# A change to a kernel

A Trainium2 kernel in raw Bass. Each change is traced through the code before it is run; then its result is given, and at the end why.

## The inputs

From the reference program:

~~~python
kernel_name = 'mk_flamingo_gated_d2_seqx_r8_9ca47d'
~~~

The reference program's inputs, by name, type and shape:

~~~text
x: float32 [16, 256, 128]
ctx_768: float32 [16, 1601, 96]
mask_BxS_bf1: bool [16, 256]
mask_BxS2_bf1: bool [16, 1601]
g_xattn: float32 [2]
g_ffn: float32 [2]
L0_xattn_Wq: float32 [128, 128]
L0_xattn_Wk: float32 [96, 128]
L0_xattn_Wv: float32 [96, 128]
L0_xattn_W_film_in: float32 [128, 256]
L0_xattn_b_film_in: float32 [256]
L0_xattn_W_film_out: float32 [128, 256]
L0_xattn_b_film_out: float32 [256]
L0_xattn_g_norm_in: float32 [128]
L0_xattn_b_norm_in: float32 [128]
L0_xattn_g_norm_out: float32 [128]
L0_xattn_b_norm_out: float32 [128]
L0_xattn_g_ffn: float32 [128]
L0_xattn_b_ffn: float32 [128]
L0_xattn_W1: float32 [128, 512]
L0_xattn_b1: float32 [512]
L0_xattn_W2: float32 [512, 128]
L0_xattn_b2: float32 [128]
L0_xattn_log_dt: float32 [128]
L0_xattn_A_re: float32 [128, 64]
L0_xattn_A_im: float32 [128, 64]
L0_xattn_C_re: float32 [128, 64]
L0_xattn_C_im: float32 [128, 64]
L0_xattn_D_skip: float32 [128]
L0_xattn_mod_gate: float32 []
L0_ffn_wg: float32 [128, 8]
L0_ffn_W: float32 [8, 128, 128]
L0_ffn_b: float32 [8, 128]
L1_xattn_w_q: float32 [128, 128]
L1_xattn_b_q: float32 [128]
L1_xattn_w_k: float32 [96, 128]
L1_xattn_b_k: float32 [128]
L1_xattn_w_v: float32 [96, 128]
L1_xattn_b_v: float32 [128]
L1_xattn_w_o: float32 [128, 128]
L1_xattn_b_o: float32 [128]
L1_ffn_Wg: float32 [128, 8]
L1_ffn_bg: float32 [8]
L1_ffn_W1: float32 [8, 128, 512]
L1_ffn_b1: float32 [8, 512]
L1_ffn_W2: float32 [8, 512, 128]
L1_ffn_b2: float32 [8, 128]
~~~

## The kernel

This version passes the check below. Parts that the changes do not touch are left out, as marked.

~~~python
from contextlib import ExitStack
import numpy as np
import concourse.bass as bass
from concourse import mybir
F32 = mybir.dt.float32
BF16 = mybir.dt.bfloat16
U8 = mybir.dt.uint8
U32 = mybir.dt.uint32
I32 = mybir.dt.int32
ALU = mybir.AluOpType
ACT = mybir.ActivationFunctionType
AX = mybir.AxisListType
P = 128
B, S, D = 16, 256, 128
T = B * S // P
QT = S // P
NK, C = 1601, 96
KT = -(-NK // P)
TAIL = NK - (KT - 1) * P
H0, DH0, TOPK = 4, 32, 32
NST, L = 64, S
H1, DH1 = 16, 8
E = 8
CAP = B * S // E
HID = 4 * D
SLOTS = T + E - 1
# ... lines 27 to 32 stand in the diff
NG = T // GT
PICK = 46
PIECES = [(c, min(PICK, NK - c)) for c in range(0, NK, PICK)]
CHUNKS = [(c, min(512, NK - c)) for c in range(0, NK, 512)]
def kn(kt):
    return P if kt < KT - 1 else TAIL
def over(ap, n):
    return ap.unsqueeze(2).to_broadcast([ap.shape[0], ap.shape[1], n])
def rows(ap, n):
    return ap.unsqueeze(1).to_broadcast([ap.shape[0], n, ap.shape[1]])
class Steps:
    def __init__(self, eng, sem):
        self.eng, self.sem, self.n = eng, sem, 0
    def add(self, ins):
        ins.then_inc(self.sem, 1)
        self.n += 1
        return ins
    def after(self):
        if self.n:
            self.eng.wait_ge(self.sem, self.n)
    def link(self, ins):
        self.add(ins)
        self.after()
        return ins
    def restart(self):
        self.after()
        self.eng.sem_clear(self.sem)
        self.n = 0
def setup_phase(nc, a, k):
    with ExitStack() as ctx:
        def sb(name, shape, dt=F32):
            return ctx.enter_context(nc.sbuf_tensor(name, shape, dt))
        sems = []
        def sem(name):
            sems.append(ctx.enter_context(nc.semaphore(name)))
            return sems[-1]
# ... lines 69 to 74 left out
        par = sb("par", [P, 4, D])
# ... lines 76 to 89 left out
        m8 = sb("m8", [B, NK], U8)
        mf = sb("mf", [B, NK])
# ... lines 92 to 100 left out
        X, X0, XF, ident = k.X, k.X0, k.XF, k.ident
# ... lines 102 to 114 left out
        def _(sp):
# ... lines 116 to 123 left out
            sp.dma_start(X[:, :, :], a["x"].rearrange("b (h p) d -> p (b h) d", p=P)).then_inc(in_x, 16)
# ... lines 125 to 141 left out
        def _(pool):
# ... lines 143 to 149 left out
            pool.dma_start(dskip[:, :], a["L0_xattn_D_skip"].unsqueeze(1)).then_inc(in_row, 16)
            for i, name in enumerate(("in", "out")):
                pool.dma_start(k.WVF[C:C + 1, 2 * D * i:2 * D * i + 2 * D],
                               a["L0_xattn_b_film_" + name].unsqueeze(0)).then_inc(in_row, 16)
# ... lines 154 to 171 left out
            pool.dma_start(k.wv1[C + 1:C + 2, :], a["L1_xattn_b_v"].unsqueeze(0)).then_inc(in_row, 16)
# ... lines 173 to 176 left out
        def _(pe):
# ... lines 178 to 207 left out
        def _(act):
# ... lines 209 to 222 left out
            nc.scalar.activation(k.TG[:, :], gates[:, :], ACT.Tanh).then_inc(dt_done, 1)
# ... lines 224 to 227 left out
            for n in range(2):
                act.wait_ge(centred, n + 1)
                nc.scalar.activation(sq[:, :, :], XF[:, :, :], ACT.Square).then_inc(squared, 1)
# ... lines 231 to 240 left out
        def _(dve):
# ... lines 242 to 349 left out
        with nc.Block() as clearing:
            @clearing.gpsimd
            def _(pool):
                for used in sems:
                    pool.sem_clear(used)
def attention0_phase(nc, a, k):
    NS = QT * H0
    with ExitStack() as ctx:
        def sb(name, shape, dt=F32):
            return ctx.enter_context(nc.sbuf_tensor(name, shape, dt))
        k.used = []
        def sem(name):
            k.used.append(ctx.enter_context(nc.semaphore(name)))
            return k.used[-1]
# ... lines 364 to 370 left out
        pr = [firsts[i // 2 % 2] if i % 2 == 0 else sb(f"prs{i}", [P, NK]) for i in range(NS)]
# ... lines 372 to 391 left out
        X0, XF, ident = k.X0, k.XF, k.ident
        ctx_in = [sem(f"ctx_in{i}") for i in range(2)]
        ready, xn_ready = sem("ready"), sem("xn_ready")
# ... lines 395 to 401 left out
        general_step, slot_begun, pool_passed = sem("general_step"), sem("slot_begun"), sem("pool_passed")
# ... lines 403 to 436 left out
        def _(sp):
            def load(b, par, after):
                if after is not None:
                    sp.wait_ge(misc_ready, after)
                n = a["ctx_768"]
                sp.dma_start(ctxn[par][:, 0:KT - 1, :],
                             n[bass.ds(b, 1), 0:(KT - 1) * P, :].rearrange("o (n p) d -> p (o n) d", p=P)
                             ).then_inc(ctx_in[par], 16)
                sp.dma_start(ctxn[par][0:TAIL, KT - 1, :],
                             n[bass.ds(b, 1), (KT - 1) * P:NK, :].rearrange("o p d -> (o p) d")
                             ).then_inc(ctx_in[par], 16)
                sp.dma_start(ctxT[par][C:C + 1, :], k.maskrow[bass.ds(b, 1), :]).then_inc(ctx_in[par], 16)
# ... lines 449 to 456 left out
            sp.wait_ge(ready, 1)
# ... lines 458 to 462 left out
        def _(pool):
# ... lines 464 to 473 left out
            pool.sem_inc(ready, 1)
# ... lines 475 to 477 left out
            def cut_of(s, j):
                pool.wait_ge(thr_ready, j + 1)
                pool.sem_inc(pool_passed, 1)
# ... lines 481 to 485 left out
            def below32_of(s, j):
                if not isinstance(j, int) or j >= 2:
                    pool.wait_ge(sides_ready, j - 1)
                pool.sem_inc(pool_passed, 1)
# ... lines 490 to 493 left out
            def keep_of(s, j):
                pool.wait_ge(below_ready, j + 1)
                g.tensor_tensor(pr[s][:, :], sc[s % 4][:, :], pr[s][:, :], ALU.subtract).then_inc(kept_ready, 1)
            def make_diag(b, s, n, turned):
# ... lines 498 to 500 left out
                pool.sem_inc(pool_passed, 1)
# ... lines 502 to 539 left out
        def _(pe):
# ... lines 541 to 544 left out
            def turn_ctx(m, par, g, n, visit):
                if g == 0:
                    pe.wait_ge(ctx_in[par], 48 * visit)
# ... lines 548 to 558 left out
            def queries(m, g, n, x_job):
# ... lines 560 to 565 left out
            def keys(m, par, g, n):
# ... lines 567 to 614 left out
            pe.wait_ge(ready, 1)
# ... lines 616 to 665 left out
        def _(act):
# ... lines 667 to 671 left out
            def x_out(m, n):
                act.wait_ge(misc_ready, n + 1)
                s_.copy(xT[:, :], m[:, 0:S]).then_inc(misc_out, 1)
# ... lines 675 to 677 left out
            def keys_out(m, b, g, n):
# ... lines 679 to 705 left out
            def scores_out_of(s, j):
# ... lines 707 to 710 left out
                s_.copy(sc[s % 4][:, :], scores[:, 0:NK]).then_inc(scores_out, 1)
# ... lines 712 to 786 left out
        def _(dve):
# ... lines 788 to 825 left out
                    def link(ins):
                        st.add(ins)
                        done = st.n
                        for _ in range(2):
                            next(ahead, None)
                        dve.wait_ge(dve_step, done)
# ... lines 832 to 865 left out
def conv_phase(nc, a, k):
# ... lines 867 to 871 left out
    with ExitStack() as ctx:
        def sb(name, shape, dt=F32):
            return ctx.enter_context(nc.sbuf_tensor(name, shape, dt))
        def sem(name):
            return ctx.enter_context(nc.semaphore(name))
# ... lines 877 to 886 left out
        flipped, flip_out, blank_ready, pool_passed = sem("flipped"), sem("flip_out"), sem("cv_blank"), sem("xc_passed")
        kf_in, keys_split, keys_saved, split_step = sem("kf_in"), sem("keys_split"), sem("keys_saved"), sem("split_step")
        XF, Y, ident, flip = k.XF, k.Y, k.ident, k.flip
# ... lines 890 to 894 left out
        def _(sp):
# ... lines 896 to 902 left out
            for b in range(EARLY):
                sp.wait_ge(keys_split, b + 1)
                for n in range(3):
                    sp.dma_start(k.keys[b, n], kparts[b][n][:, :]).then_inc(keys_saved, 16)
            sp.wait_ge(keys_saved, 48 * EARLY)
        @block.gpsimd
        def _(pool):
            for c in range(CHUNKS_C):
# ... lines 911 to 914 left out
                nc.gpsimd.tensor_copy(xc[c % 2][:, :, :, :], by_channel(XF, c)).then_inc(xc_ready, 1)
# ... lines 916 to 918 left out
        def _(pe):
# ... lines 920 to 959 left out
        def _(act):
            for g in range(NG):
                act.wait_ge(flipped, g + 1)
                nc.scalar.copy(group(XF, g).rearrange("p j d -> p (j d)"), tp[g % 2][:, 0:GT * D]).then_inc(flip_out, 1)
# ... lines 964 to 969 left out
        def _(dve):
# ... lines 971 to 974 left out
            st.after()
# ... lines 976 to 983 left out
            for c in range(CHUNKS_C):
# ... lines 985 to 987 left out
                v.tensor_copy(by_channel(Y, c), tp[c % 2][:, :].rearrange("p (h d b) -> p h d b", h=QT, d=CH)[:, :, :, 0:B]
# ... lines 989 to 991 left out
def middle_phase(nc, a, k):
    LAST_PRIOR = (T - 1).bit_length() % 2
    with ExitStack() as ctx:
        def sb(name, shape, dt=F32):
            return ctx.enter_context(nc.sbuf_tensor(name, shape, dt))
        def sem(name):
            return ctx.enter_context(nc.semaphore(name))
        X, X0, Y, FO, ident = k.X, k.X0, k.Y, k.FO, k.ident
# ... lines 1000 to 1009 left out
        identb = sb("m_identb", [P, P], BF16)
        before, all1 = sb("m_before", [P, P], BF16), sb("m_all1", [P, P], BF16)
# ... lines 1012 to 1015 left out
        prior = [sb(f"m_prior{i}", [P, T, E], BF16) for i in range(2)]
# ... lines 1017 to 1020 left out
        hq = [sb(f"hq{i}", [P, GT, D]) for i in range(2)]
        hTq = [sb(f"hTq{i}", [P, GT * P]) for i in range(2)]
# ... lines 1023 to 1028 stand in the diff
                self.mv = [sb(f"{name}_mv{i}", [P, GT, 2]) for i in range(2)]
                self.var = [sb(f"{name}_var{i}", [P, GT]) for i in range(2)]
                self.rstd = [sb(f"{name}_rstd{i}", [P, GT]) for i in range(2)]
                self.shift = [sb(f"{name}_shift{i}", [P, GT]) for i in range(2)]
                self.var_ready, self.rstd_ready = sem(name + "_var_ready"), sem(name + "_rstd_ready")
            def sums(self, dve, st, src, g):
# ... lines 1035 to 1037 left out
                st.after()
                for j in range(GT):
                    st.add(v.bn_aggr(self.mv[g % 2][:, j, :], self.stats[:, j, :]))
                st.after()
                st.link(v.tensor_scalar(self.var[g % 2][:, :], self.mv[g % 2][:, :, 1], EPS, None, ALU.add))
                dve.sem_inc(self.var_ready, 1)
            def scale(self, pool, st, g, with_shift):
                g_, i = nc.gpsimd, g % 2
                pool.wait_ge(self.var_ready, g + 1)
                st.link(g_.tensor_tensor(self.rstd[i][:, :], self.var[i][:, :], k.mhalf[:, 0:GT], ALU.pow))
                if with_shift:
                    st.link(g_.tensor_scalar(self.shift[i][:, :], self.mv[i][:, :, 0], -1.0, 0.0, ALU.mult, ALU.add))
                    st.link(g_.tensor_tensor(self.shift[i][:, :], self.shift[i][:, :], self.rstd[i][:, :], ALU.mult))
# ... lines 1051 to 1057 left out
        bank = [ctx.enter_context(nc.psum_tensor(f"bank{i}", [P, 512], F32)) for i in range(8)]
# ... lines 1059 to 1061 left out
        mb, eT, kt, ob, tpq, qp = bank[0:2], bank[2:4], bank[4], bank[5], bank[6], bank[7]
        w_in, rows_in, w_ready, fold_ready = sem("f_w_in"), sem("rows_in"), sem("f_w_ready"), sem("fold_ready")
        film_in = [sem(f"film_in{i}") for i in range(2)]
        x_ready, hn_ready, tp_ready, hT_ready, hid_ready, gelu_done, out_ready, out_read = (
            sem(n) for n in ("x_ready", "hn_ready", "tp_ready", "hT_ready", "hid_ready", "gelu_done", "out_ready", "out_read"))
# ... lines 1067 to 1071 left out
            sem("m_" + n) for n in ("kt_ready", "kT_ready", "mb_ready", "he_ready", "ex_done", "eT_ready", "oT_ready",
                                    "ob_ready", "x_done"))
        hq_ready, tpq_ready, hTq_ready, qp_ready, qf_ready, parts_ready = (
# ... lines 1075 to 1080 stand in the diff
            for name, t in (("g_ffn", gcol), ("b_ffn", bcol)):
                sp.dma_start(t[:, :], a["L0_xattn_" + name].unsqueeze(1)).then_inc(w_in, 16)
            for g in range(NG):
                if g >= 2:
                    sp.wait_ge(x_ready, g - 1)
                sp.dma_start(group(FO, g), k.film_out[g * GT:(g + 1) * GT].rearrange("t p d -> p t d")
                             ).then_inc(film_in[g % 2], 16)
# ... lines 1088 to 1093 stand in the diff
            for g in range(NG):
                sp.wait_ge(parts_ready, g + 1)
# ... lines 1096 to 1104 stand in the diff
            st = Steps(pool, pool_step)
            def constants():
                st.link(g_.memset(all1[:, :], 1.0))
                st.link(g_.affine_select(out=before[:, :], in_=all1[:, :], compare_op=ALU.is_gt, fill=0.0, base=0,
                                         pattern=[[1, P]], channel_multiplier=-1))
                st.link(g_.iota(rank[:, :], [[-1, E]], base=E, channel_multiplier=0, allow_small_or_imprecise_dtypes=True))
                st.link(g_.memset(identb[:, :], 0.0))
                st.link(g_.affine_select(out=identb[:, :], in_=identb[:, :], compare_op=ALU.not_equal, fill=1.0, base=0,
                                         pattern=[[-1, P]], channel_multiplier=1))
                st.link(g_.memset(sel[:, :, :], 0.0))
# ... lines 1115 to 1120 stand in the diff
            for i in range(NG + 2):
                if 2 <= i:
                    n_out.scale(pool, st, i - 2, True)
# ... lines 1124 to 1132 left out
        def _(dve):
            v = nc.vector
            st = Steps(dve, dve_step)
            def rows_in_of(g):
                x, f = xt[g % 3], group(FO, g)
                dve.wait_ge(film_in[g % 2], 16 * (g // 2 + 1))
                st.link(v.tensor_tensor(x[:, :, :], group(Y, g), f[:, :, 0:D], ALU.mult))
                st.link(v.tensor_tensor(x[:, :, :], x[:, :, :], f[:, :, D:2 * D], ALU.add))
                st.link(v.tensor_tensor(x[:, :, :], x[:, :, :], group(X0, g), ALU.add))
                dve.sem_inc(x_ready, 1)
# ... lines 1143 to 1149 left out
            def onto_stream(g):
                o = on[g % 2]
                dve.wait_ge(on_ready, GT * (g + 1))
                st.link(v.tensor_tensor(o[:, :, :], o[:, :, :], rows(rowsb["g_norm_out"][:, :], GT), ALU.mult))
                st.link(v.tensor_tensor(o[:, :, :], o[:, :, :], rows(rowsb["b_norm_out"][:, :], GT), ALU.add))
                st.link(v.tensor_tensor(group(X, g), group(X, g), o[:, :, :], ALU.add))
                dve.sem_inc(on_read, 1)
                n_m.sums(dve, st, group(X, g), g)
            def mixture_rows(g):
# ... lines 1159 to 1161 left out
                for j in range(GT):
                    st.add(v.tensor_scalar(hm[g % 2][:, j, :], X[:, g * GT + j, :], n_m.mv[g % 2][:, j, 0:1],
                                           n_m.rstd[g % 2][:, j:j + 1], ALU.subtract, ALU.mult))
                st.after()
# ... lines 1166 to 1171 left out
            for i in range(NG + 3):
# ... lines 1173 to 1178 left out
                if i == 1:
                    dve.wait_ge(rows_in, 32)
                    for n in ("g_norm_out", "b_norm_out"):
                        st.link(v.tensor_scalar(rowsb[n][:, :], rowsb[n][:, :], k.TG[:, 0:1], None, ALU.mult))
# ... lines 1183 to 1186 left out
            st.link(v.tensor_reduce(mx[:, :], lg, AX.X, ALU.max))
# ... lines 1188 to 1190 left out
            st.link(v.tensor_tensor(pri[:, :, :], pri[:, :, :], rows(rank[:, :], T), ALU.mult))
            st.link(v.tensor_reduce(mx[:, :], pri[:, :, :], AX.X, ALU.max))
# ... lines 1193 to 1227 left out
            def split(g):
                dve.wait_ge(qf_ready, g + 1)
                if g >= 2:
                    dve.wait_ge(saved[g % 2], 48 * (g // 2))
# ... lines 1232 to 1245 left out
        def _(pe):
# ... lines 1247 to 1318 left out
            for i in range(NG + 1):
# ... lines 1320 to 1334 left out
                if 1 <= i:
# ... lines 1336 to 1338 left out
                    t.matmul(qp[:, :], k.wq1[:, :], hTq[(i - 1) % 2][:, :], start=True, stop=True).then_inc(qp_ready, 1)
        @block.scalar
        def _(act):
# ... lines 1342 to 1372 left out
            for i in range(NG + 1):
                if 1 <= i:
# ... lines 1375 to 1380 left out
                    n_q.apply(act, hq[(i - 1) % 2], group(X, i - 1), i - 1, hq_ready)
# ... lines 1382 to 1385 left out
                if 1 <= i:
                    act.wait_ge(qp_ready, i)
                    if i >= 3:
                        act.wait_ge(parts_ready, i - 2)
# ... lines 1390 to 1398 stand in the diff
    MJ = 4 * QT * 2
    SB = 3
    LAG = 2
    WIN = NK // 4 + 1
    with ExitStack() as ctx:
        def sb(name, shape, dt=F32):
# ... lines 1405 to 1416 stand in the diff
        mparts = sb("mparts", [P, QT, 3, 2, H1 // 2], BF16)
        identb = sb("identb", [P, P], BF16)
        mT = sb("mT", [3 * H1, QT, P], BF16)
        ot = [sb(f"ot{i}", [P, S]) for i in range(HG)]
        rd = sb("rd", [P, QT * H1])
        ao = sb("ao", [P, QT, D])
        aoT = sb("aoT", [P, S])
        wps = [ctx.enter_context(nc.psum_tensor(f"wps{i}", [P, 1024], F32)) for i in range(2)]
# ... lines 1425 to 1437 stand in the diff
        class Part:
            def nothing(*_):
# ... lines 1440 to 1443 left out
        START = HG * MJ + 2 + MJ
        PER = HG * MJ + 2 + 3
        def base(b):
            if isinstance(b, int) and b == 0:
                return START
            return START + PER * b - 3 - (MJ if isinstance(b, int) and b == B - 1 else 0)
        def job_slot(b, par, n):
            return (n + (0 if isinstance(b, int) and b == 0 else 1 + par) + START) % 2
        def walk(eng, do):
# ... lines 1453 to 1459 left out
            def batch(b, par, visits, first, follow):
                count[0] = 0
                for g in range(HG):
                    mg = (g + 1) % HG
                    ahead = 1 if g < HG - 1 else 2
                    beside = follow >= ahead
                    if g == HG - 1 and follow >= 1:
                        do.split_maxima(b + 1)
                    for kt in range(KT):
                        do.scores(b, par, g, kt, first)
                        for n in range(MJ * kt // KT, MJ * (kt + 1) // KT if beside else 0):
                            job(do.maxima, b, par, b + ahead, (par + ahead) % 2, visits[ahead], *job_args(mg, n), n == 0)
                        if kt >= LAG:
                            do.values(b, par, g, kt - LAG, first)
                        elif g:
                            do.values(b, par, g - 1, KT - LAG + kt, first)
                        elif not first:
                            do.values(b - 1, 1 - par, HG - 1, KT - LAG + kt, False)
                        if kt == LAG - 1 and g:
                            do.group_end(b, g - 1)
                        if kt == LAG - 1 and not g and not first:
                            do.group_end(b - 1, HG - 1)
                        if not g and not first:
# ... lines 1483 to 1488 left out
                        if g == HG - 1 and follow >= 1 and kt in (5, 6):
                            job(do.guard, b, par, b + 1, kt - 5)
                do.batch_end()
            for g in range(HG + 1):
                for n in range(MJ):
                    if g == HG and n == MJ // 2:
                        do.split_maxima(0)
                    num = g * MJ + n
                    do.maxima(g // HG, g // HG, 1, *job_args(g % HG, n), n == 0, num, wps[num % 2])
            for q in range(2):
                num = (HG + 1) * MJ + q
# ... lines 1500 to 1508 left out
            for kt in range(KT - LAG, KT):
                do.values(B - 1, 1, HG - 1, kt, False)
            do.group_end(B - 1, HG - 1)
            end = base(B - 1) + count[0]
            for n, part in enumerate((do.result, do.turn, do.output)):
                part(B - 1, end + n, wps[(job_slot(B - 1, 1, count[0]) + n) % 2])
        @block.gpsimd
        def _(pool):
            g_ = nc.gpsimd
            st = Steps(pool, pool_step)
            st.link(g_.memset(identb[:, :], 0.0))
# ... lines 1520 to 1531 stand in the diff
                pool.wait_ge(vn_in, 16 * (b + 1))
                if not isinstance(b, int) or b >= 2:
                    pool.wait_ge(pv_done, KT * HG * (b - 1))
                pool.sem_inc(pool_passed, 1)
                for kt in range(KT):
                    st.add(g_.tensor_copy(va[par][0:kn(kt), kt, :, 0:DH1],
                                          vn[0:kn(kt), kt, :].rearrange("p (h d) -> p h d", d=DH1)))
                st.restart()
                pool.sem_inc(va_ready, 1)
            def split_keys(b):
                n_ = b - 2
                if not (isinstance(b, int) and b == 2):
                    pool.wait_ge(k.keys_out, 48 * n_)
                pool.dma_start(kfb[:, :], k.keysf[bass.ds(b, 1), :, :].rearrange("o p c -> (o p) c")
                               ).then_inc(k.kf_back, 16)
                pool.wait_ge(k.kf_back, 16 * (n_ + 1))
                pool.sem_inc(pool_passed, 1)
                for n in range(3):
                    st.link(g_.tensor_copy(kpb[n][:, :], kfb[:, :]))
                    pool.dma_start(k.keys[bass.ds(b, 1), n, :, :].rearrange("o p c -> (o p) c"), kpb[n][:, :]
                                   ).then_inc(k.keys_out, 16)
                    if n < 2:
                        st.link(g_.tensor_tensor(kfb[:, :], kfb[:, :], kpb[n][:, :], ALU.subtract))
# ... lines 1555 to 1560 stand in the diff
                spread_values(2 * i, 0)
                split_keys(2 * i + 2)
                spread_values(2 * i + 1, 1)
                split_keys(2 * i + 3)
            spread_values(B - 2, 0)
            spread_values(B - 1, 1)
            pool.wait_ge(k.keys_out, 48 * (B - 2))
        @block.sync
# ... lines 1569 to 1580 stand in the diff
                    qb = qall[odd, :, :, pr, bass.ds(b * S, S)]
                    for i, (qp, kp) in enumerate(PAIRS):
                        r = slice(ROWS * odd + DH1 * i, ROWS * odd + DH1 * (i + 1))
                        sp.dma_start(ks[par][r, pr, :], kb[kp]).then_inc(kq_in[par][g], 16)
                        sp.dma_start(qs[par][r, 4 * g + odd:4 * g + 4:2, :], qb[qp]).then_inc(kq_in[par][g], 16)
            def load_values(b, started):
                if started:
                    sp.wait_ge(va_ready, b)
                sp.dma_start(vn[:, :, :].rearrange("p n d -> p (n d)"),
                             k.values[bass.ds(b, 1), :, :].rearrange("o p c -> (o p) c")).then_inc(vn_in, 16)
            def guard(b, par, started):
# ... lines 1592 to 1595 left out
                sp.wait_ge(mT_saved, 16 * (b + 1))
                src = k.guards[par].rearrange("(n o h) c -> o n h c", n=3, o=2)
                for odd in range(2):
# ... lines 1599 to 1617 stand in the diff
                batch(2 * i + 2, 0)
            batch(B - 3, 1)
            guard(B - 1, 1, True)
            sp.wait_ge(guard_in, 32 * B)
        @block.tensor
        def _(pe):
            t = nc.tensor
            do = Part()
            def work(job):
# ... lines 1627 to 1634 stand in the diff
                    ins = t.matmul(buf[:, 512 * odd:512 * odd + WIN], qs[par][r, h + odd, q * P:q * P + P],
                                   ks[par][r, h // 2, (WIN - 1) * c:(WIN - 1) * c + WIN], start=True, stop=True)
                ins.then_inc(work_ready, 1)
            def guard(b, q, job, buf):
                pe.wait_ge(mparts_ready, b + 1)
                work(job)
                pe.sem_inc(pe_passed, 1)
                t.transpose(buf[0:3 * H1, 0:P // 2].bitcast(BF16), mparts[:, q, :, :, :].rearrange("p n o h -> p (n o h)"),
                            identb[:, :]).then_inc(work_ready, 1)
            def scores(b, par, g, kt, first):
                if g == 0 and kt == 0:
                    pe.wait_ge(guard_in, 32 * (b + 1))
                for i in range(2):
                    for odd in range(2):
                        u = 2 * kt + odd
                        if i == 0 and not (first and g == 0 and u < SB):
                            pe.wait_ge(p_ready, UNITS * HG * b + UNITS * g + u
                                       - (1 if g == 0 and u < UNITS * HG % SB else SB - 1))
                        r = slice(ROWS * odd, ROWS * odd + GUARD + 3)
                        h = 4 * g + odd + 2 * i
                        ins = t.matmul(sps[(UNITS * g + u) % SB][0:kn(kt), i, :],
                                       ks[par][r, h // 2, kt * P:kt * P + kn(kt)], qs[par][r, h, :], start=True, stop=True)
                        if i == 1:
                            ins.then_inc(s_ready, 1)
            def values(b, par, g, kt, first):
                if g == 0 and kt == 0:
# ... lines 1661 to 1669 stand in the diff
            def result(b, job, buf):
                pe.wait_ge(ops_read, HG * b + HG)
                work(job)
                for q in range(QT):
                    for g in range(HG):
# ... lines 1675 to 1694 left out
        def _(act):
            do = Part()
            def scores(b, par, g, kt, first):
                for u in (2 * kt, 2 * kt + 1):
                    act.wait_ge(s_ready, UNITS * HG * b + UNITS * g + u + 1)
                    if not (first and UNITS * g + u < 8):
                        act.wait_ge(pv_done, KT * HG * b + (UNITS * g + u) // 2 - 3)
                    rows_ = kn(kt)
                    nc.scalar.activation(pb[(UNITS * g + u) % 8][0:rows_, :, :], sps[(UNITS * g + u) % SB][0:rows_, :, :],
                                         ACT.Exp).then_inc(p_ready, 1)
            def group_end(b, g):
                act.wait_ge(pv_done, KT * (HG * b + g + 1))
                nc.scalar.copy(ot[g][:, :], ops[:, 0:S]).then_inc(ops_read, 1)
            do.scores, do.group_end = scores, group_end
            walk(act, do)
        @block.vector
        def _(dve):
# ... lines 1712 to 1722 stand in the diff
                v.tensor_reduce(mx4[:, q, h:h + 2, c], both, AX.X, ALU.max).then_inc(work_read, 1)
                maxima.last = job
            def split_maxima(b):
                dve.wait_ge(work_read, maxima.last + 1)
                st.link(v.tensor_reduce(mneg[:, :, :], mx4[:, :, :, :], AX.X, ALU.max, negate=True))
# ... lines 1728 to 1731 left out
                        st.link(v.tensor_tensor(rest, rest, mparts[:, :, n, :, :], ALU.subtract))
                dve.sem_inc(mparts_ready, 1)
            def guard(b, q, job, buf):
# ... lines 1735 to 1740 stand in the diff
            def result(b, job, buf):
                dve.wait_ge(work_ready, job + 1)
                r = buf[:, :].rearrange("p (n w) -> p n w", w=VW)
                st.link(v.reciprocal(rd[:, :], r[:, :, DH1]))
                o = ao[:, :, :].rearrange("p q (h d) -> p (q h) d", d=DH1)
                st.link(v.tensor_tensor(o, r[:, :, 0:DH1], over(rd[:, :], DH1), ALU.mult))
                dve.sem_inc(work_read, 1)
                dve.sem_inc(ao_ready, 1)
            def turn(b, job, buf):
                dve.wait_ge(work_ready, job + 1)
                st.link(v.tensor_copy(aoT[:, :], buf[:, 0:S]))
                dve.sem_inc(work_read, 1)
                dve.sem_inc(aoT_ready, 1)
            def output(b, job, buf):
                dve.wait_ge(work_ready, job + 1)
                x = X[:, bass.ds(QT * b, QT), :].rearrange("p q d -> p (q d)")
                st.link(v.scalar_tensor_tensor(out=x, in0=buf[:, 0:QT * D], scalar=k.TG[:, 1:2], in1=x, op0=ALU.mult,
# ... lines 1758 to 1761 left out
            do.batch_end = st.restart
            walk(dve, do)
def mixture1_phase(nc, a, k):
    XB, OB = 8, 4
    with ExitStack() as ctx:
        def sb(name, shape, dt=F32):
            return ctx.enter_context(nc.sbuf_tensor(name, shape, dt))
        def sem(name):
            return ctx.enter_context(nc.semaphore(name))
        def ps(name, shape=(P, 512)):
            return ctx.enter_context(nc.psum_tensor(name, list(shape), F32))
# ... lines 1773 to 1782 left out
        R = sb("e_rows", [P, T, ROW])
# ... lines 1784 to 1790 left out
        before, all1 = sb("e_before", [P, P], BF16), sb("e_all1", [P, P], BF16)
# ... lines 1792 to 1794 left out
        tiles, ends, base = sb("e_tiles", [P, E]), sb("e_ends", [P, E]), sb("e_base", [P, E])
# ... lines 1796 to 1809 left out
        X, ident = k.X, k.ident
# ... lines 1811 to 1829 left out
        def _(sp):
# ... lines 1831 to 1850 left out
        def _(pool):
            g_ = nc.gpsimd
# ... lines 1853 to 1866 left out
            for g in range(NG):
                st.add(g_.tensor_copy(R[:, GT * g:GT * g + GT, D:2 * D], X[:, GT * g:GT * g + GT, :]))
                if g == NG // 2:
                    pool.wait_ge(var_ready, 1)
                    g_.tensor_tensor(rstd[:, :], var[:, :], k.mhalf[:, 0:T], ALU.pow).then_inc(rstd_ready, 1)
# ... lines 1872 to 1896 left out
        def _(dve):
# ... lines 1898 to 1967 left out
        def _(pe):
# ... lines 1969 to 2003 left out
            def first(s, e):
# ... lines 2005 to 2043 left out
        def _(act):
# ... lines 2045 to 2066 left out
def flamingo_kernel(nc, a, out):
    with ExitStack() as ctx:
        k = Kept()
        ctx.enter_context(nc.allow_non_contiguous_dma(reason="hidden biases, a few KB, laid out by channel"))
        def sb(name, shape, dt=F32):
            return ctx.enter_context(nc.sbuf_tensor(name, shape, dt))
# ... lines 2073 to 2076 left out
        k.kf_back, k.keys_out = ctx.enter_context(nc.semaphore("kf_back")), ctx.enter_context(nc.semaphore("keys_out"))
        k.X = sb("X", [P, T, D])
# ... lines 2079 to 2081 left out
        k.TG = sb("TG", [P, 4])
        k.wq1, k.wo1 = sb("wq1", [P, D]), sb("wo1", [P, D])
        k.bq1, k.bo1 = sb("bq1", [P, 1]), sb("bo1", [P, D])
        k.maskrow = dram("maskrow", [B, NK])
        k.film_out = dram("film_out", [T, P, 2 * D])
        k.kern, k.kernpad = dram("kern", [P, L]), dram("kernpad", [P, 3 * P])
        k.keys, k.keysf = dram("keys", [B, 3, P, NK], BF16), dram("keysf", [B, P, NK])
        k.values = dram("values", [B, P, KT * D])
        k.queries = dram("queries", [3, P, B * S], BF16)
        k.guards = dram("guards", [2, 3 * H1, S], BF16)
        k.sorted = dram("sorted", [SLOTS * P, ROW])
        k.b1p, k.b2p = dram("b1p", [3, E, HID], BF16), dram("b2p", [3, E, D], BF16)
        with ExitStack() as layer0:
            def sb0(name, shape, dt=F32):
                return layer0.enter_context(nc.sbuf_tensor(name, shape, dt))
# ... lines 2097 to 2099 left out
            def later_loads(a):
                return ((k.wq1[:, :], a["L1_xattn_w_q"]), (k.wo1[:, :], a["L1_xattn_w_o"]),
                        (k.bq1[:, :], a["L1_xattn_b_q"].unsqueeze(1)), (k.bo1[:, :], a["L1_xattn_b_o"].partition_broadcast(P)),
                        (k.wk1[:, :], a["L1_xattn_w_k"]), (k.wv1[0:C, :], a["L1_xattn_w_v"]),
                        (k.bk1[:, :], a["L1_xattn_b_k"].unsqueeze(1)),
                        (k.w1_0[:, :], a["L0_xattn_W1"]), (k.w2_0[:, :, :], a["L0_xattn_W2"].rearrange("(c p) d -> p c d", p=P)),
                        (k.b1_0[:, :], a["L0_xattn_b1"].rearrange("(c p) -> p c", p=P)),
                        (k.b2_0[:, :], a["L0_xattn_b2"].unsqueeze(0)),
                        (k.wg0[:, :], a["L0_ffn_wg"]), (k.bm0[:, :], a["L0_ffn_b"]))
            k.later_loads = later_loads
# ... lines 2110 to 2117 stand in the diff
                        return folded.enter_context(nc.sbuf_tensor(name, shape, dt))
                    k.WVF = sbf("WVF", [C + 1, 4 * D])
# ... lines 2120 to 2122 left out
                    setup_phase(nc, a, k)
                    attention0_phase(nc, a, k)
# ... lines 2125 to 2132 stand in the diff
    import numpy as _np
    import concourse.bacc as _bacc
# ... lines 2135 to 2149 left out
~~~

## The check

Each version is built for the chip and then run in the instruction-level simulator with its race detector on. The run must end, and the outputs must be finite and agree with the reference within bounds. A version can fail by a data race, a semaphore race, a deadlock, NaN or inf, wrong values, a read of memory that it has not written, or a refusal by the build. The simulator fills memory that was never written with NaN and refuses most reads of bytes that still belong to an earlier tile. The race detector takes semaphore waits and drains, with what follows from them, as order. Queue order serves between TensorE's matmuls and transposes, except in the row-tile case below; on another engine it does not order a compute instruction's write after an earlier compute instruction's read, whatever the distance. It also counts as data races, when nothing orders them, two engines on one PSUM bank and 32-partition quadrant, reads included; two matmuls from different row tiles of one tiling mode into one bank and quadrant; and two Pool instructions in which different Q7 cores both read or both write the same 16 partitions, the cores being counted from each operand's start partition. A wait on an engine's compute instruction covers its earlier compute instructions. Most reads of SBUF or PSUM bytes last written under another tensor's name are refused, padding included.

## Change 1, to the kernel above

~~~diff
--- before.py
+++ after.py
@@ -27,6 +27,9 @@
 ROW = 2 * D + 4
 EPS = 1e-5
 BIG = 1e30
+PAIRS = [(0, 0), (1, 0), (2, 0), (0, 1), (1, 1), (2, 1), (0, 2)]
+ROWS = 64
+GUARD = DH1 * len(PAIRS)
 HIDDEN = 2.0 ** 45
 GONE = -3e38
 GT = 4
@@ -1023,6 +1026,7 @@
         qf = [sb(f"q_f{i}", [P, GT * P]) for i in range(2)]
         parts = [[sb(f"q_p{i}{n}", [P, GT * P], BF16) for n in range(3)] for i in range(2)]
         blank = sb("m_blank", [P, ROW])
+        ones3 = sb("m_ones3", [3, NK], BF16)
         class Norm:
             def __init__(self, name):
                 self.stats = sb(name + "_stats", [P, GT, 6])
@@ -1075,6 +1079,7 @@
             sem("q_" + n) for n in ("hq_ready", "tpq_ready", "hTq_ready", "qp_ready", "qf_ready", "parts_ready"))
         saved = [sem(f"q_saved{i}") for i in range(2)]
         dve_step, pool_step, blank_ready, blanked = sem("m_dve_step"), sem("m_pool_step"), sem("m_blank_ready"), sem("m_blanked")
+        ones_ready, keys_in, queries_in = sem("m_ones_ready"), sem("m_keys_in"), sem("m_queries_in")
         block = ctx.enter_context(nc.Block())
         @block.sync
         def _(sp):
@@ -1088,6 +1093,18 @@
                 if g == 1:
                     for name, t in rowsb.items():
                         sp.dma_start(t[:, :], a["L0_xattn_" + name].partition_broadcast(P)).then_inc(rows_in, 16)
+            sp.wait_ge(x_ready, NG)
+            sp.wait_ge(ones_ready, 1)
+            kall = k.keys.rearrange("b n (pr o d) c -> b o n d pr c", o=2, d=DH1)
+            qall = k.queries.rearrange("n (pr o d) c -> o n d pr c", o=2, d=DH1)
+            for b in range(2):
+                for odd in range(2):
+                    for i, (_, kp) in enumerate(PAIRS):
+                        r = slice(ROWS * odd + DH1 * i, ROWS * odd + DH1 * (i + 1))
+                        sp.dma_start(k.ks[b][r, :, :], kall[b, odd, kp]).then_inc(keys_in, 16)
+                    r = ROWS * odd + GUARD
+                    sp.dma_start(k.ks[b][r:r + 3, :, :], ones3[:, :].unsqueeze(1).to_broadcast([3, H1 // 2, NK])
+                                 ).then_inc(keys_in, 16)
             sp.wait_ge(blank_ready, 1)
             for s in range(SLOTS):
                 sp.dma_start(k.sorted[s * P:s * P + P, :], blank[:, :]).then_inc(blanked, 16)
@@ -1096,9 +1113,19 @@
                 for n in range(3):
                     sp.dma_start(k.queries[n, :, g * GT * P:(g + 1) * GT * P], parts[g % 2][n][:, :]
                                  ).then_inc(saved[g % 2], 16)
+                if g == 1:
+                    sp.wait_ge(saved[0], 48)
+                    for b in range(2):
+                        for odd in range(2):
+                            for i, (qp, _) in enumerate(PAIRS):
+                                r = slice(ROWS * odd + DH1 * i, ROWS * odd + DH1 * (i + 1))
+                                sp.dma_start(k.qs[b][r, odd:H1:2, :], qall[odd, qp, :, :, b * S:(b + 1) * S]
+                                             ).then_inc(queries_in, 16)
             for i in range(2):
                 sp.wait_ge(saved[i], 48 * NG // 2)
             sp.wait_ge(blanked, 16 * SLOTS)
+            sp.wait_ge(keys_in, 16 * 2 * 2 * (len(PAIRS) + 1))
+            sp.wait_ge(queries_in, 16 * 2 * 2 * len(PAIRS))
         @block.gpsimd
         def _(pool):
             g_ = nc.gpsimd
@@ -1115,6 +1142,8 @@
                 st.link(g_.affine_select(out=sel[:, :, :], in_=sel[:, :, :], compare_op=ALU.not_equal, fill=1.0, base=0,
                                          pattern=[[-1, E], [0, P]], channel_multiplier=1))
                 pool.sem_inc(consts, 1)
+                st.link(g_.memset(ones3[:, :], 1.0))
+                pool.sem_inc(ones_ready, 1)
                 st.link(g_.memset(blank[:, :], 0.0))
                 st.link(g_.iota(blank[:, 2 * D:ROW].bitcast(I32), [[0, ROW - 2 * D]], base=B * S, channel_multiplier=0))
                 pool.sem_inc(blank_ready, 1)
@@ -1390,9 +1419,6 @@
                     s_.activation(qf[(i - 1) % 2][:, :], qp[:, :], ACT.Identity, bias=k.bq1[:, 0:1], scale=DH1 ** -0.5
                                   ).then_inc(qf_ready, 1)
 def attention1_phase(nc, a, k):
-    PAIRS = [(0, 0), (1, 0), (2, 0), (0, 1), (1, 1), (2, 1), (0, 2)]
-    ROWS = 64
-    GUARD = DH1 * len(PAIRS)
     HG = H1 // 4
     VW = 32
     UNITS = 2 * KT
@@ -1405,12 +1431,9 @@
             return ctx.enter_context(nc.sbuf_tensor(name, shape, dt))
         def sem(name):
             return ctx.enter_context(nc.semaphore(name))
-        ks = [sb(f"ks{i}", [P, H1 // 2, NK], BF16) for i in range(2)]
-        qs = [sb(f"qs{i}", [P, H1, S], BF16) for i in range(2)]
-        vn = sb("vn", [P, KT, D])
-        kfb = sb("kfb", [P, NK])
+        ks, qs, vn, kfb = k.ks, k.qs, k.vn, k.kfb
         kpb = [sb(f"kpb{n}", [P, NK], BF16) for n in range(3)]
-        va = [sb(f"va{i}", [P, KT, H1, VW]) for i in range(2)]
+        va = [sb(f"va{i}", [P, KT, H1, DH1 + 1]) for i in range(2)]
         pb = [sb(f"pb{i}", [P, 2, S]) for i in range(8)]
         mx4 = sb("mx4", [P, QT, H1, 4])
         mneg = sb("mneg", [P, QT, H1])
@@ -1425,13 +1448,13 @@
         sps = [ctx.enter_context(nc.psum_tensor(f"sps{i}", [P, 2, S], F32)) for i in range(SB)]
         ops = ctx.enter_context(nc.psum_tensor("ops", [P, 512], F32))
         X, ident = k.X, k.ident
-        ready, vn_in, va_ready = sem("a_ready"), sem("vn_in"), sem("va_ready")
+        vn_in, va_ready, ops_blank, biased = sem("vn_in"), sem("va_ready"), sem("ops_blank"), sem("a_biased")
         kq_in = [[sem(f"kq_in{i}{g}") for g in range(HG)] for i in range(2)]
         work_ready, work_read = sem("work_ready"), sem("work_read")
         mparts_ready, mT_ready, mT_saved, guard_in = (sem("mparts_ready"), sem("mT_ready"), sem("mT_saved"),
                                                       sem("guard_in"))
         s_ready, p_ready, pv_done, ops_read = sem("s_ready"), sem("p_ready"), sem("pv_done"), sem("ops_read")
-        pe_passed, pool_passed, ks_ready = sem("a_pe_passed"), sem("a_pool_passed"), sem("ks_ready")
+        pe_passed, pool_passed = sem("a_pe_passed"), sem("a_pool_passed")
         sp_passed = sem("a_sp_passed")
         ao_ready, aoT_ready, dve_step, pool_step = sem("ao_ready"), sem("aoT_ready"), sem("a_dve_step"), sem("a_pool_step")
         block = ctx.enter_context(nc.Block())
@@ -1520,12 +1543,6 @@
             st.link(g_.affine_select(out=identb[:, :], in_=identb[:, :], compare_op=ALU.not_equal, fill=1.0, base=0,
                                      pattern=[[-1, P]], channel_multiplier=1))
             for i in range(2):
-                st.link(g_.memset(qs[i][:, :, :], 0.0))
-                pool.sem_inc(ready, 1)
-            for i in range(2):
-                st.add(g_.memset(va[i][:, :, :, :], 0.0))
-            st.after()
-            for i in range(2):
                 st.add(g_.memset(va[i][:, :, :, DH1:DH1 + 1], 1.0))
             st.restart()
             def spread_values(b, par):
@@ -1555,6 +1572,10 @@
                 st.restart()
             spread_values(0, 0)
             spread_values(1, 1)
+            st.link(g_.tensor_scalar(k.bo1[:, :], k.bo1[:, :], k.TG[:, 1:2], 0.0, ALU.mult, ALU.add))
+            st.link(g_.tensor_tensor(X[:, :, :], X[:, :, :], rows(k.bo1[:, :], T), ALU.add))
+            pool.sem_inc(biased, 1)
+            st.restart()
             for b in (2, 3):
                 split_keys(b)
             with pool.Fori(1, B // 2 - 1) as i:
@@ -1569,12 +1590,11 @@
         def _(sp):
             kall = k.keys.rearrange("b n (pr o d) c -> b o n d pr c", o=2, d=DH1)
             qall = k.queries.rearrange("n (pr o d) c -> o n d pr c", o=2, d=DH1)
-            def load(b, par, g, started):
-                if started:
-                    sp.wait_ge(pv_done, KT * (HG * (b - 2) + g + 1))
-                    sp.sem_inc(sp_passed, 1)
-                    sp.wait_ge(k.keys_out, 48 * (b - 1))
-                    sp.sem_inc(sp_passed, 1)
+            def load(b, par, g):
+                sp.wait_ge(pv_done, KT * (HG * (b - 2) + g + 1))
+                sp.sem_inc(sp_passed, 1)
+                sp.wait_ge(k.keys_out, 48 * (b - 1))
+                sp.sem_inc(sp_passed, 1)
                 pr = slice(2 * g, 2 * g + 2)
                 for odd in range(2):
                     kb = kall[bass.ds(b, 1), odd, :, :, pr, :].rearrange("b n d pr c -> (b n) d pr c")
@@ -1599,19 +1619,15 @@
                     r = ROWS * odd + GUARD
                     sp.dma_start(qs[par][r:r + 3, odd:H1:2, :], src[odd]).then_inc(guard_in, 16)
             for b in range(2):
-                sp.wait_ge(ready, b + 1)
-                sp.wait_ge(ks_ready, b + 1)
-                for g in range(HG):
-                    load(b, b, g, False)
                 load_values(b, b == 1)
             guard(0, 0, False)
             def batch(b, par):
                 for g in range(HG - 2):
-                    load(b + 2, par, g, True)
+                    load(b + 2, par, g)
                 load_values(b + 2, True)
                 guard(b + 1, 1 - par, not (isinstance(b, int) and b == 0))
                 for g in range(HG - 2, HG):
-                    load(b + 2, par, g, True)
+                    load(b + 2, par, g)
             batch(0, 0)
             with sp.Fori(0, (B - 4) // 2) as i:
                 batch(2 * i + 1, 1)
@@ -1627,8 +1643,8 @@
                 if not (isinstance(job, int) and job < 2):
                     pe.wait_ge(work_read, job - 1)
             def maxima(b, par, visit, h, q, c, opens, job, buf):
-                if opens:
-                    pe.wait_ge(kq_in[par][h // 4], 16 * 2 * 2 * len(PAIRS) * visit)
+                if opens and not (isinstance(visit, int) and visit == 1):
+                    pe.wait_ge(kq_in[par][h // 4], 16 * 2 * 2 * len(PAIRS) * (visit - 1))
                 work(job)
                 for odd in range(2):
                     r = slice(ROWS * odd, ROWS * odd + GUARD)
@@ -1661,9 +1677,11 @@
                     pe.wait_ge(va_ready, b + 1)
                 if kt == 0 and not (first and g == 0):
                     pe.wait_ge(ops_read, HG * b + g)
+                if kt == 0 and first and g == 0:
+                    pe.wait_ge(ops_blank, 1)
                 pe.wait_ge(p_ready, UNITS * HG * b + UNITS * g + 2 * kt + 2)
                 for i in range(4):
-                    ins = t.matmul(ops[VW * i:VW * i + VW, 0:S], va[par][0:kn(kt), kt, 4 * g + i, :],
+                    ins = t.matmul(ops[VW * i:VW * i + DH1 + 1, 0:S], va[par][0:kn(kt), kt, 4 * g + i, :],
                                    pb[(UNITS * g + 2 * kt + i % 2) % 8][0:kn(kt), i // 2, :],
                                    start=(kt == 0), stop=(kt == KT - 1))
                 ins.then_inc(pv_done, 1)
@@ -1712,11 +1730,8 @@
             v = nc.vector
             st = Steps(dve, dve_step)
             do = Part()
-            for i in range(2):
-                st.link(v.memset(ks[i][:, :, :], 1.0))
-                dve.sem_inc(ks_ready, 1)
-            st.link(v.tensor_scalar(k.bo1[:, :], k.bo1[:, :], k.TG[:, 1:2], None, ALU.mult))
-            st.link(v.tensor_tensor(X[:, :, :], X[:, :, :], rows(k.bo1[:, :], T), ALU.add))
+            st.link(v.memset(ops[:, :], 0.0))
+            dve.sem_inc(ops_blank, 1)
             def maxima(b, par, visit, h, q, c, opens, job, buf):
                 dve.wait_ge(work_ready, job + 1)
                 both = buf[:, :].rearrange("p (i w) -> p i w", i=2)[:, :, 0:WIN]
@@ -1735,6 +1750,8 @@
                 dve.wait_ge(work_ready, job + 1)
                 if q == 0 and not (isinstance(b, int) and b == 0):
                     dve.wait_ge(mT_saved, 16 * b)
+                if isinstance(b, int) and b == 0 and q == 0:
+                    dve.wait_ge(biased, 1)
                 st.link(v.tensor_copy(mT[:, q, :], buf[0:3 * H1, 0:P // 2].bitcast(BF16)))
                 dve.sem_inc(work_read, 1)
                 dve.sem_inc(mT_ready, 1)
@@ -2110,8 +2127,8 @@
             with ExitStack() as attn0:
                 def sba(name, shape, dt=F32):
                     return attn0.enter_context(nc.sbuf_tensor(name, shape, dt))
-                k.X0 = sba("X0", [P, T, D])
-                k.XF = sba("XF", [P, T, D])
+                XX = sba("XX", [P, 2, T, D])
+                k.X0, k.XF = XX[:, 0, :, :], XX[:, 1, :, :]
                 k.flip = sba("flip", [P, P])
                 with ExitStack() as folded:
                     def sbf(name, shape, dt=F32):
@@ -2125,8 +2142,16 @@
                 k.Y = sba("Y", [P, T, D])
                 k.FO = sba("FO", [P, T, 2 * D])
                 conv_phase(nc, a, k)
+                flat = [t.rearrange("p a d -> p (a d)") for t in
+                        (k.FO[:, :, :], XX[:, :, :, :].rearrange("p i t d -> p (i t) d"), k.Y[:, :, :])]
+                words = H1 // 2 * NK // 2
+                k.ks = [t[:, 0:words].bitcast(BF16).rearrange("p (r c) -> p r c", c=NK) for t in flat[0:2]]
+                k.kfb = flat[0][:, words:words + NK]
+                k.vn = flat[1][:, words:words + KT * D].rearrange("p (t d) -> p t d", d=D)
+                k.qs = [flat[2][:, i * H1 * S // 2:(i + 1) * H1 * S // 2].bitcast(BF16).rearrange("p (h c) -> p h c", c=S)
+                        for i in range(2)]
                 middle_phase(nc, a, k)
-        attention1_phase(nc, a, k)
+                attention1_phase(nc, a, k)
         mixture1_phase(nc, a, k)
 _OUT = ((B, S, D), "float32")
 def kernel(**inputs):
~~~

### Trace

1. Hunks in order.
- PAIRS, ROWS and GUARD become module constants.
- Middle: new `ones3` [3, NK] BF16; new semaphores `ones_ready`, `keys_in`, `queries_in`.
- Middle SP: after `x_ready` it loads `k.ks` for batches 0 and 1; at g == 1 it loads `k.qs`; two end waits are added.
- Middle Pool: memset of `ones3`.
- Attention1: `ks, qs, vn, kfb` become views; `va` shrinks from 32 to 9 columns; `ready` and `ks_ready` go; `ops_blank` and `biased` come.
- Attention1 Pool: qs and va memsets removed; bias onto X added. SP: first loads removed. PE: `kq_in` target is `visit - 1`; `ops` outputs are 9 partitions. DVE: `ops` memset replaces the ks memset and the bias; guard waits on `biased`.
- Top: XX holds X0 and XF; views cut from FO, XX and Y; attention1 moves inside attn0.

2. View bounds. `words` = 8*1601//2 = 6404 fp32 words. FO has 32*256 = 8192 per partition: kfb ends at 6404+1601 = 8005. XX has 2*32*128 = 8192: vn ends at 6404+13*128 = 8068. Y has 4096: each qs takes 16*256/2 = 2048, two fill it exactly. 12808 bf16 split as 8 rows of 1601. Every later access is under the names FO, XX or Y, so no renamed bytes arise. The views stay inside their tensors.

3. Space. Attention1 loses ks 51232, qs 16384, vn 6656, kfb 6404 and 38272 of va, 118948 bytes in all; it now sits above XX 32768, Y 16384, FO 32768 and flip 512, which is 82432, plus layer-0 weights whose printed shapes are a few KiB each. That is a likely fall. Middle grows by about 3.2 KiB; its total cannot be formed.

4. Do the ks DMAs in the middle overwrite live FO, X0 or Y? Readers printed are `rows_in_of`: `group(Y, g)`, `f[:, :, 0:D]`, `f[:, :, D:2 * D]`, `group(X0, g)`, each under `st.link`, then `dve.sem_inc(x_ready, 1)`. NG = 32/4 = 8, and SP holds `sp.wait_ge(x_ready, NG)` before the first ks DMA. The earlier FO film DMAs were waited on by DVE through `film_in`, so their order follows too. XF is not named in the middle's handle list; its conv users ended with the conv block. Hidden middle lines could read X0 or Y again; none printed does. Closed on the printed lines by `sp.wait_ge(x_ready, NG)`.

5. Can that wait deadlock? DVE reaches eight `x_ready` in its first loop, needing film loads and row weights, which SP issued before the wait. `ones_ready` comes from Pool in `constants()`, just before `blank_ready`, which SP already needed. Nothing printed before `x_ready` 8 needs the stores to `k.sorted` or `k.queries`; on the DVE `saved` is waited on only in `split`, after the routing. No cycle is seen.

6. Keys read from DRAM: `kall[b, odd, kp]` is [8, 8, 1601], matching `k.ks[b][r, :, :]`. Batches 0 and 1 of `k.keys` come from conv, which ends with `sp.wait_ge(keys_saved, 48 * EARLY)`; `split_keys` begins at b = 2, matching EARLY = 2 (its definition is not printed). Ones: source [3, 1, NK] broadcast to [3, 8, NK]; a source may repeat, and bf16 goes to bf16, so no cast on the SP queue. `ones3` is memset whole before `ones_ready`.

7. Queries at g == 1. Group 0 covers columns 0 to 511, exactly batches 0 and 1 (b*256 to b*256+256). Its three stores raise `saved[0]` to 48; group 2's stores are not issued before the wait, since SP issues them later, so 48 is the full count. Group 1 and later write columns from 512. The Trainium skill's page on DMA says a later DMA must wait for the full completion count; this one does. The DVE's `split(2)` wait of 48 on `saved[0]` is unaffected.

8. Final counts: `keys_in` 2*2*(7+1) DMAs of 16 = 512, the constant waited on; `queries_in` 2*2*7*16 = 448, likewise. Both precede the block's end, so attention1 finds the bytes landed.

9. Which rows do the matmuls read? `maxima` reads 64*odd to +56 of ks and qs: all seven pairs of 8 rows. `scores` reads +59: ks rows 56 to 58 are ones; qs rows 56 to 58 come from `guard`, behind `pe.wait_ge(guard_in, 32 * (b + 1))`. Later `load` writes only rows below 56, so the ones persist through visits 2 to 8. No unwritten row is read.

10. `kq_in`: each `load` gives 2*7*2*16 = 896 per group? Recount: the two DMAs sit inside the pair loop inside the odd loop, 2*7*2 = 28 DMAs, 448. The PE target is 16*2*2*7 = 448 per visit. Correct figure 448; visit 2 waits 448*1, the first load of that parity. Visit 1 needs none, from step 8. If a loop's register visit were 1, the target would be 0, harmless.

11. `va` at 9 columns: column 8 is memset on all partitions and tiles, with `st.restart()` after. Columns 0 to 7 are written by `spread_values` for `kn(kt)` partitions, just those the matmul reads (65 in the tail). The removed zero fill has no reader left. Its waits, `st.after()` between two memsets, protected only overlapping writes that are gone.

12. `ops`: outputs 32*i to 32*i+9. ACT still copies `ops[:, 0:S]` on 128 partitions, so partitions 9 to 31 of each quadrant must be finite. `v.memset(ops[:, :], 0.0)` is a 4-byte PSUM write. The skill's PSUM page says that a start clears bits, not data, and inactive partitions keep their data; so the zeros stay for all 64 groups. Could a later matmul add onto them? No output names them. First start at kt = 0 overwrites the nine rows. PE waits `ops_blank` 1 in the first values call (b = 0, g = 0, kt = 0), and DVE increments after `st.link`. PE then ACT through `pv_done`; no bank conflict with the memset. VW stays 32 in the output base and in `result`, so head offsets agree.

13. Bias moved to Pool: `tensor_scalar` of bo1 by `TG[:, 1:2]`, plus 0.0, then X plus the broadcast row; all SBUF, linked. `biased` follows. The DVE's first X access is `output`, after `guard(0, 0, ...)` on the same engine, where `dve.wait_ge(biased, 1)` stands. The prologue's guard lines are left out, but the guard for batch 0 carries an integer b there. Pool reaches the bias after `spread_values(1, 1)`, which needs `vn_in` 32; SP's second load needs `va_ready` 1, given after spread 0. No dependence on DVE, so no cycle. `st.restart()` then clears after its own wait.

14. vn and kfb: vn is first DMAed by `load_values(0, ...)`, kfb by `split_keys(2)`, both waited on by Pool. Both lie above word 6404, clear of the ks halves.

15. X0 and XF become three-dimensional APs instead of handles; printed uses index them with three slices or `group`, which an AP takes.

16. Weighing: no printed line fails. The riskiest access is the early ks DMA over FO and X0, closed by `sp.wait_ge(x_ready, NG)`; next the full-height copy of `ops`, closed by the memset with `ops_blank`. Residual doubt lies in hidden middle lines and in space. The forecast is a pass.

Verdict before the run: it passes the check (chance of passing: 80 in 100).

### Result

The version failed with a data race.

~~~text
RaceCondition: Single-core race (core 0)
READ(identb) without proper synchronization with prior op WRITE(identb) which is Pool instruction #1149, but this READ is only synchronized with Pool instructions through #1147.
Prior Instruction I-9802 :  PL TensorScalarAffineSelect out=[dt.bfloat16@identb_set:[[128, 128], [1, 128]]] in=[R[Pool_val_1065353216_9803], dt.bfloat16@identb_set:[[128, 128], [1, 128]]] base=0 pattern=[[-1, 128]] channel_multiplier=1 compare_op=AluOpType.not_equal fill_value=nan  update:S[a_pool_step]++1
Current Instruction I-11334 :  PE Matmult out=[dt.bfloat16@wps0_set:[[2048, 48], [1, 128]]] in=[dt.bfloat16@identb_set:[[128, 128], [1, 128]], dt.bfloat16@mparts_set:[[96, 128], [1, 48]]] start_tensor_calc=True stop_tensor_calc=True is_transpose=True tile_size=(128, 64) tile_position=(0, 0)  update:S[work_ready]++1
~~~

## Trying a fix

The message names Pool #1149, the `affine_select` that finishes `identb`, and the PE transpose of `mparts` into `wps0`, which is synchronized with Pool only through #1147. Before the change, Pool raised `ready` after `identb`, SP waited on it and then raised `kq_in`, and PE waited on `kq_in` for its first `maxima`. The change removed `ready` and the visit 1 wait, so that chain is gone. `mparts_ready` comes from DVE, and its printed work before `guard(0, ...)` waits on nothing from Pool; `biased` stands after the PE transpose. PE's first `va_ready` wait is in `values`, which likely follows the prologue guards. The first PE guard therefore needs a Pool signal raised after `identb`. `va_ready` reaching 1 supplies it: `spread_values(0, 0)` follows `identb` on Pool and is preceded by linked steps. It needs only SP's first value load, so no new semaphore is required. The other removed waits have replacements or protected only writes that are gone.

~~~diff
--- before.py
+++ after.py
@@ -1654,4 +1654,6 @@
             def guard(b, q, job, buf):
                 pe.wait_ge(mparts_ready, b + 1)
+                if isinstance(b, int) and b == 0 and q == 0:
+                    pe.wait_ge(va_ready, 1)
                 work(job)
                 pe.sem_inc(pe_passed, 1)
~~~

Pool finishes and waits on `identb` before it raises `va_ready`, so the new wait orders the transpose, and queue order carries it to later guards. No cycle appears: `spread_values(0, 0)` needs `vn_in` 16 and nothing from PE. The second increment follows the counted one on Pool, so it does not race with the wait. The risk is a second fault behind this one, in the `ops` memset, the shared views or left-out lines. Chance of passing: 82 in 100.

The patched version passed the check.

The run confirms that `va_ready` reaching 1 orders the making of `identb` before the first PE guard; the patched version was not run on a chip. It cures the fault but orders more than needed: the first transpose now also follows batch 0's value load and the copies of `spread_values(0, 0)`, an overlap given up. That PE's first `values` follows the prologue guards rests on left-out lines, but the message bears it out: a `va_ready` wait before the transpose would have synchronized it beyond Pool #1149. No other printed place calls for the same repair.

## Why change 1 failed

A wait orders everything that its producer finished and waited on before the increment, constants included, and removing it removes all of that order that nothing else gives. The rule comes from the check: only waits, drains and what follows from them order engines. Before the change, `sp.wait_ge(ready, b + 1)` and the visit 1 wait protected the transpose.

The skill's architecture page calls unsynchronised access by independent engines a real hazard, so a chip has it too. The 80 maxima jobs before the transpose may make a stale read rare, but they do not order it after Pool's write.

The trace in hindsight. Step 10 went wrong at "Visit 1 needs none, from step 8". It asked only whether the ks and qs bytes had landed, and assumed that the wait guarded nothing else.

Step 1 recorded that `ready` goes, but no step listed what `sp.wait_ge(ready, b + 1)` had ordered; step 11 did this only for the waits between the va memsets. No step visited `identb`. The printed context showed enough: `st.link(g_.memset(identb[:, :], 0.0))` and its `affine_select` stand above the removed `pool.sem_inc(ready, 1)`, and the PE's `guard` waits only on `mparts_ready` and, through `work(job)`, `work_read`.

The recounts of 6404 words, 512, 448 and 118948 bytes hold. The trace named no fault at all, and step 16's "no printed line fails" was false: the printed `t.transpose` in the PE's `guard` races. The patched version leaves the views and counts of steps 2 and 8 as they were.

To carry over. When a change removes a semaphore or exempts a first-trip wait because its data now arrives earlier, list everything the producer wrote or read before that increment, constants such as an identity included, and find another wait, or a chain of waits, that orders each one before the engine that reads or overwrites it.
